# A graph network stack with convolution, relational and attention layers

A Trainium2 kernel in raw Bass, and a series of changes to it. Each change is traced through the code, then its result is given.

The kernel builds an adjacency matrix from the edge list and runs the layers L0a, L0b, a relational layer, L1, L2a, L2b and L3 over `NT` tiles of 128 nodes. For each dense stage the tensor engine transposes a tile into banks 0, 1 and 6 of `ps`, the scalar engine writes a high part, the vector engine subtracts to get a low part, and three products per block accumulate in banks 2 to 5. The attention layers also build score rows in PSUM, weigh the adjacency with a masked exponential, and divide by a row sum made with `ones_r`. The `sp` queue loads weights, bias rows and residual tiles, and `pool` builds constants and runs the indirect transfers. Semaphore counts per tile, block and column order all of this across the engines.

## The inputs

The reference program's inputs, by name, type and shape:

~~~text
x: float32 [1250, 768]
src: int32 [20000]
dst: int32 [20000]
edge_type_34: int32 [20000]
L0_gnn_W1: float32 [768, 768]
L0_gnn_b1: float32 [768]
L0_gnn_W2: float32 [768, 768]
L0_gnn_b2: float32 [768]
L1_gnn_W_rel: float32 [34, 768, 768]
L1_gnn_W_root: float32 [768, 768]
L1_gnn_b_rgcn: float32 [768]
L1_gnn_W_gcn: float32 [768, 768]
L1_gnn_b_gcn: float32 [768]
L2_gnn_W1: float32 [768, 768]
L2_gnn_att_src1: float32 [768]
L2_gnn_att_dst1: float32 [768]
L2_gnn_b1: float32 [768]
L2_gnn_W2: float32 [768, 768]
L2_gnn_att_src2: float32 [768]
L2_gnn_att_dst2: float32 [768]
L2_gnn_b2: float32 [768]
L3_gnn_W: float32 [768, 768]
L3_gnn_b: float32 [768]
~~~

## The kernel

This version passes the check below. Parts that the changes do not touch are left out, as marked.

~~~python
from contextlib import ExitStack
from types import SimpleNamespace
import concourse.bass as bass
from concourse import mybir
P = 128
F32 = mybir.dt.float32
F32R = mybir.dt.float32r
I32 = mybir.dt.int32
U16 = mybir.dt.uint16
BF16 = mybir.dt.bfloat16
ALU = mybir.AluOpType
ACT = mybir.ActivationFunctionType
AX = mybir.AxisListType
ds = bass.ds
FAR = 1.0e30
EPS = 1.0e-5
SLOPE = 0.2
QUAD = 4
def stage(sem, name, names):
    return SimpleNamespace(**{n: sem(f"{name}_{n}") for n in names.split()})
def gnn_stack(nc, A, out):
    x, src, dst, rel = A["x"], A["src"], A["dst"], A["edge_type_34"]
    N, D = x.shape
    E = src.shape[0]
    NR = A["L1_gnn_W_rel"].shape[0]
    KB = D // P
    KG = KB // 2
    HF = D // 2
    NT = -(-N // P)
    NP = NT * P
    EC = -(-E // P)
    ECP = -(-(EC + QUAD - 1) // QUAD) * QUAD
    EFULL = E // P
    ELAST = E - EFULL * P
    CH = NR + (E - 1) // P
    CH += CH % 2
    RC = CH + 1
    YROWS = ECP * P + P
    LASTROWS = N - (NT - 1) * P
    assert D % (2 * P) == 0 and NT % 2 == 0 and NR % 2 == 0 and KB == 6 and ELAST > 0
    x_state = nc.dram_tensor("x_state", (NP, D), F32).ap()
    h_table = nc.dram_tensor("h_table", (NP, D), F32).ap()
    records = nc.dram_tensor("records", (P * RC, 2), I32).ap()
    messages = nc.dram_tensor("messages", (YROWS, D), F32).ap()
    inv_table = nc.dram_tensor("inv_table", (NP * NR, 1), F32).ap()
    with ExitStack() as ctx:
        def sb(name, shape, dt):
            return ctx.enter_context(nc.sbuf_tensor(name, shape, dt))
        def sem(name):
            return ctx.enter_context(nc.semaphore(name))
# ... lines 51 to 76 left out
        ctl_half = sb("ctl_half", [1, 2], I32)
        ctl_quad = sb("ctl_quad", [1, NT + 1], I32)
        ctl_col = sb("ctl_col", [1, NT], I32)
        deg = sb("deg", [P, NT], F32)
        dinv = sb("dinv", [P, NT], F32)
        att = sb("att", [P, 2, NT], F32)
        att_two = sb("att_two", [P, 2, 1], F32)
        seg_max = sb("seg_max", [P, 2, NT], F32)
        stats = sb("stats", [P, 2, 6], F32)
        mv = sb("mv", [P, 5], F32)
        att_s, att_d = att[:, 0, :], att[:, 1, :]
        w_edge = w_index[:].bitcast(F32)
        n_small = NR + 6
        small = bias[:, 0:8 * n_small].rearrange("p (a n) -> p a n", a=8)
        smalli = bias[:, 8 * n_small:10 * n_small].bitcast(I32).rearrange("p (a n) -> p a n", a=2)
        inv_cnt = bias[:, 10 * n_small:10 * n_small + NT * NR].rearrange("p (t r) -> p t r", t=NT)
        w_b = xw[:].rearrange("p a t d -> p (a t d)")[:, 0:2 * KB * D].rearrange("p (a k d) -> p a k d", a=2, k=KB)
        w_slot = [w_a[:], w_b]
        y_part = xw[:, :, 0:QUAD, :]
# ... lines 96 to 128 left out
        ps = ctx.enter_context(nc.psum_tensor("ps", [P, 8, 512], F32))
        ps_flat = ps[:].rearrange("p b n -> p (b n)")
        turn_bank = (0, 1, 6)
        def turn_out(k):
            return ps[:, turn_bank[k // 2], (k % 2) * P:(k % 2 + 1) * P]
        def turn_group(g):
            return ps[:, turn_bank[g], 0:2 * P]
        def acc_out(u):
            return ps[:, 2 + 2 * u:4 + 2 * u, 0:HF]
        def halves(ap):
            return ap.rearrange("p (h n) -> p h n", h=2)
        LIST = ["L0a", "L0b"] + ["rel"] * NR + ["root", "L1", "L2a", "L2b", "L3"]
# ... lines 141 to 151 left out
        C = stage(sem, "adj", "self_hot hot mm evac turned copied inv root dinv chain")
        LN = stage(sem, "ln0", "land stat root norm act chain")
        STAGES = ("L0a", "L0b", "L1", "L2a", "L2b", "L3")
        T_sems = vars(stage(sem, "t", "copied turned high low mm ohigh ofree"))
        T = {n: SimpleNamespace(**T_sems, first=i * NT, last=(i + 1) * NT) for i, n in enumerate(STAGES)}
        SUM, NORM = "bias xin xadd xout ", "stat root norm act chain "
        G = {"L0a": stage(sem, "gL0a", "bias norm act"),
# ... lines 159 to 166 left out
        S = {n: stage(sem, "s" + n, "att_row pen best turned diag row z clip exp mask chain kept") for n in ("L2a", "L2b")}
        R = stage(sem, "rel", "addr got wgot wkept turned high low mm ybuf yout stored")
        y_store = [sem(f"y_store{u}") for u in range(2)]
        Q = stage(sem, "sum", "bias copied turned high low mm yhigh ylow ymm ofree")
        y_land = [sem(f"y_land{b}") for b in range(2)]
        block = ctx.enter_context(nc.Block())
        RESID = ("L0b", "L1", "L2b", "L3")
        BIAS = {"L0a": "L0_gnn_b1", "L0b": "L0_gnn_b2", "L1": "L1_gnn_b_gcn", "L2a": "L2_gnn_b1", "L2b": "L2_gnn_b2",
                "L3": "L3_gnn_b"}
        DENSE = {"L0a": "L0_gnn_W1", "L0b": "L0_gnn_W2", "root": "L1_gnn_W_root", "L1": "L1_gnn_W_gcn",
                 "L2a": "L2_gnn_W1", "L2b": "L2_gnn_W2", "L3": "L3_gnn_W"}
        QMAX = NT * (ECP // QUAD)
        BH = NT // 2
        def tile_pairs(eng, body):
            with eng.Fori(0, NT // 2 - 1) as i:
                for u in range(2):
                    body(2 * i + u, u, True, True)
            body(NT - 2, 0, True, False)
            body(NT - 1, 1, False, False)
        def bounds(eng, table, at, hi):
            return (eng.value_load(table[0:1, ds(at, 1)], min_val=0, max_val=hi),
                    eng.value_load(table[0:1, ds(at + 1, 1)], min_val=0, max_val=hi))
        def quads(eng, t):
            q0, q1 = bounds(eng, ctl_quad, t, QMAX)
            return q0, q1, eng.value_load(ctl_col[0:1, ds(t, 1)], min_val=0, max_val=EC - 1)
        def column(c0, q, q0, k, last=ECP - 1):
            return nc.s_assert_within(c0 + q * QUAD + k - q0 * QUAD, 0, last,
                                      skip_runtime_bounds_check_because="a tile's quads end within the padded columns")
        def tile_rows(ap, t):
            return ap[:, ds(t, 1), :].rearrange("p a d -> p (a d)")
        def score_row(t, which):
            return ps_flat[:, ds(t % 2 * (6 * 512) + which * 512, P)]
        @block.sync
        def _(sp):
            for a, v in enumerate((src, dst, rel)):
                sp.dma_start(stage_a[:, a, :], v[0:P * P].rearrange("(j i) -> j i", i=P)).then_inc(pre.rows, 16)
            sp.wait_ge(pre.pads, 1)
            for a, v in enumerate((src, dst, rel)):
                sp.dma_start(stage_b[0:EFULL - P, a, :], v[P * P:EFULL * P].rearrange("(j i) -> j i", i=P))\
                  .then_inc(pre.rows2, 16)
                sp.dma_start(stage_b[EFULL - P:EFULL - P + 1, a, 0:ELAST], v[EFULL * P:E].rearrange("(j i) -> j i", j=1))\
# ... lines 208 to 219 left out
            def half_weights(h, w):
                sp.dma_start(w_raw[:, 3 * h:3 * h + 3, :], w[3 * h * P:3 * (h + 1) * P, :].rearrange("(k p) d -> p k d", p=P))\
                  .then_inc(w_land[h], 16)
            def dense_weights(n, w):
                for h in range(2):
                    sp.wait_ge(w_low, 2 * n - 1 + h)
                    half_weights(h, w)
            def bias_row(name, signal, after, count):
                sp.wait_ge(after, count)
                sp.dma_start(bias[:], A[name].rearrange("(a d) -> a d", a=1).broadcast_to([P, D])).then_inc(signal, 16)
            def residual_tiles(n):
                g = G[n]
                def one(t, u, more, _):
                    sp.wait_ge(g.xout, 16 * t)
                    if n != "L3":
                        sp.wait_ge(g.norm, t)
                    sp.dma_start(xtile, x_state[ds(t * P, P), :]).then_inc(g.xin, 16)
                    sp.wait_ge(g.xadd, t + 1)
                    if n != "L3":
                        sp.dma_start(x_state[ds(t * P, P), :], xtile).then_inc(g.xout, 16)
                    elif more:
                        sp.dma_start(out[ds(t * P, P), :], xtile).then_inc(g.xout, 16)
                    else:
                        sp.dma_start(out[t * P:N, :], xtile[0:LASTROWS, :]).then_inc(g.xout, 16)
                    if n == "L0b":
                        sp.wait_ge(g.table, 16 * t)
                        sp.wait_ge(g.act, t + 1)
                        sp.dma_start(h_table[ds(t * P, P), :], tile_rows(h_act, t)).then_inc(g.table, 16)
                tile_pairs(sp, one)
                sp.wait_ge(g.xout, 16 * NT)
                if n == "L0b":
                    sp.wait_ge(g.table, 16 * NT)
            sp.wait_ge(pre.eq_done, 1)
            for h in range(2):
                half_weights(h, A[DENSE["L0a"]])
            sp.wait_ge(C.inv, NT)
            sp.dma_start(inv_table.rearrange("(t p r) a -> p t (r a)", p=P, r=NR), inv_cnt).then_inc(inv_store, 16)
            sp.wait_ge(x_copy, 16)
            sp.wait_ge(x_zero, 16)
            sp.wait_ge(y_zero, 16 * 2)
            sp.wait_ge(C.turned, NT)
            def first_norm(t, u, more, _):
                sp.wait_ge(LN.norm, t)
                sp.dma_start(xtile, x_state[ds(t * P, P), :]).then_inc(LN.land, 16)
            tile_pairs(sp, first_norm)
            sp.wait_ge(inv_store, 16)
            bias_row(BIAS["L0a"], G["L0a"].bias, C.dinv, 1)
            dense_weights(w_no["L0b"], A[DENSE["L0b"]])
            bias_row(BIAS["L0b"], G["L0b"].bias, G["L0a"].ofree, G["L0a"].last + 2)
            w_rel = A["L1_gnn_W_rel"]
            dense_weights(w_no["rel"], w_rel[0])
            residual_tiles("L0b")
            with sp.Fori(1, NR) as r:
# ... lines 273 to 276 left out
                      .then_inc(w_land[h], 16)
            dense_weights(w_no["root"], A[DENSE["root"]])
            bias_row("L1_gnn_b_rgcn", Q.bias, G["L0b"].ofree, G["L0b"].last + 2)
            sp.wait_ge(w_low, 2 * (w_no["root"] + 1))
            sp.wait_ge(R.stored, 1)
            with sp.Fori(0, NT) as t:
                q0, q1, c0 = quads(sp, t)
                with sp.Fori(q0, q1) as q:
                    for b in range(2):
                        j = column(c0, q, q0, 2 * b, ECP - 2)
                        sp.wait_ge(Q.ylow, q * QUAD + 2 * b + 2)
                        sp.dma_start(y_raw[b], messages[ds(j * P, 2 * P), :].rearrange("(a p) d -> p a d", p=P))\
                          .then_inc(y_land[b], 16)
            sp.wait_ge(Q.ofree, NT + 2)
            for h in range(2):
                half_weights(h, A[DENSE["L1"]])
            bias_row(BIAS["L1"], G["L1"].bias, Q.ofree, NT + 2)
            dense_weights(w_no["L2a"], A[DENSE["L2a"]])
            residual_tiles("L1")
            for n, last, nxt in (("L2a", "L1", "L2b"), ("L2b", "L2a", "L3")):
                sp.wait_ge(G[last].ofree, G[last].last + 2)
                if n == "L2a":
                    sp.wait_ge(G[last].norm, NT)
                for k, part in enumerate(("src", "dst")):
                    a = A[f"L2_gnn_att_{part}{1 if n == 'L2a' else 2}"]
                    sp.dma_start(att_rows[k], a.rearrange("(a d) -> a d", a=1).broadcast_to([P, D])).then_inc(S[n].att_row, 16)
                bias_row(BIAS[n], G[n].bias, T[n].ofree, T[n].last + 2)
                dense_weights(w_no[nxt], A[DENSE[nxt]])
                if n == "L2b":
                    sp.wait_ge(S[n].best, 2 * NT)
                    residual_tiles(n)
            bias_row(BIAS["L3"], G["L3"].bias, G["L2b"].ofree, G["L2b"].last + 2)
            sp.wait_ge(G["L2b"].norm, NT)
            residual_tiles("L3")
        @block.gpsimd
        def _(pool):
            pool.memset(stage_b, -1).then_inc(pre.pads, 1)
            pool.memset(agg_f, 0.0).then_inc(pre.zeros, 1)
            pool.memset(ident[:], 0.0).then_inc(pre.const, 1)
# ... lines 316 to 320 left out
            pool.iota(consts[:, 2:3], pattern=[[1, 1]], base=CH, channel_multiplier=RC,
                      allow_small_or_imprecise_dtypes=True).then_inc(pre.const, 1)
            pool.iota(iota_n[:], pattern=[[1, NP]], base=0, channel_multiplier=0,
                      allow_small_or_imprecise_dtypes=True).then_inc(pre.const, 1)
            pool.iota(node_of[:], pattern=[[P, NT]], base=0, channel_multiplier=1,
                      allow_small_or_imprecise_dtypes=True).then_inc(pre.const, 1)
            pool.iota(col_no, pattern=[[1, ECP]], base=0, channel_multiplier=0,
                      allow_small_or_imprecise_dtypes=True).then_inc(pre.const, 1)
            pool.iota(col_up, pattern=[[1, ECP]], base=1, channel_multiplier=0,
                      allow_small_or_imprecise_dtypes=True).then_inc(pre.const, 1)
            pool.iota(col_down, pattern=[[-1, ECP]], base=ECP, channel_multiplier=0,
                      allow_small_or_imprecise_dtypes=True).then_inc(pre.const, 1)
            pool.memset(w_index[:], 0).then_inc(pre.const, 1)
            pool.wait_ge(pre.const, 13)
# ... lines 335 to 345 left out
            def put(j, k, turn):
                pool.wait_ge(rec_slot[k], 16 * turn)
                pool.sem_inc(pool_turn, 1)
                pool.tensor_copy(rec_stage[:, k, :], rec_out[:, ds(j, 1), :].rearrange("p a w -> p (a w)"))\
                    .then_inc(pre.rec_copy, 1)
                pool.wait_ge(pre.rec_copy, j + 1)
                pool.sem_inc(pool_turn, 1)
                pool.indirect_dma_start(out=records, out_offset=bass.IndirectOffsetOnAxis(rec_stage[:, k, 0:1], 0),
                                        in_=rec_stage[:, k, 1:3], in_offset=None).then_inc(rec_slot[k], 16)
# ... lines 355 to 365 left out
            def gather(c, copied):
                pool.tensor_copy(gather_at[:], rec_in[:, ds(c, 1), 0:1].rearrange("p a w -> p (a w)")).then_inc(R.addr, 1)
                pool.tensor_copy(w_at[:], w_index[:, ds(c, 1)]).then_inc(R.addr, 1)
                pool.wait_ge(R.addr, copied)
                pool.sem_inc(pool_turn, 1)
                pool.indirect_dma_start(out=rows[:, 0, :], out_offset=None, in_=h_table,
                                        in_offset=bass.IndirectOffsetOnAxis(gather_at[:], 0)).then_inc(R.got, 16)
                pool.indirect_dma_start(out=w_got[:], out_offset=None, in_=inv_table,
                                        in_offset=bass.IndirectOffsetOnAxis(w_at[:], 0)).then_inc(R.wgot, 16)
# ... lines 375 to 402 left out
        def _(act):
            def split_high(n, slot, after, count):
                act.wait_ge(after, count)
                for h in range(2):
                    act.wait_ge(w_land[h], n * 16 + 16)
                    act.activation(w_slot[slot][:, 0, 3 * h:3 * h + 3, :], w_raw[:, 3 * h:3 * h + 3, :], ACT.Copy)\
                       .then_inc(w_high, 1)
            def turn_high(s, t, busy):
                for g in range(KG):
                    act.wait_ge(s.turned, KG * t + (g + 1))
                    if busy:
                        act.wait_ge(s.mm, KG * t + (g + 1 - KG))
                    act.activation(h_t[:, 0, 2 * g:2 * g + 2, :], turn_group(g).rearrange("p (k n) -> p k n", k=2), ACT.Copy)\
                       .then_inc(s.high, 1)
            def transform(n):
                s = T[n]
                turn_high(s, s.first, False)
                def one(t, u, more, _):
                    if more:
                        turn_high(s, t + (s.first + 1), True)
                    act.wait_ge(s.mm, KG * t + KG * (s.first + 1))
                    act.activation(halves(tile_rows(xw[:, 0], t)), acc_out(u), ACT.Copy,
                                   scale=dinv[:, ds(t, 1)] if n not in S else 1.0).then_inc(s.ohigh, 1)
                tile_pairs(act, one)
            def root_and_relu(s, t, root):
                if root:
                    act.wait_ge(s.stat, t + 1)
                    act.activation(mv[:, 2:3], mv[:, 1:2], ACT.Sqrt, bias=consts[:, 0:1]).then_inc(s.root, 1)
                act.wait_ge(s.norm, t + 1)
                act.activation(tile_rows(h_act, t), tile_rows(h_act, t), ACT.Relu).then_inc(s.act, 1)
            def agg_gcn(n):
                g = G[n]
                def high(t, busy):
                    for k in range(2):
                        if busy:
                            act.wait_ge(g.mm, 2 * t + (2 * g.first + k - 1))
                        act.activation(agg_w[:, 0, BH * k:BH * (k + 1), :], adj[:, BH * k:BH * (k + 1), ds(t * P, P)], ACT.Copy)\
                           .then_inc(g.high, 1)
                high(0, False)
                def one(t, u, more, _):
                    if more:
                        high(t + 1, True)
                    if n != "L3":
                        root_and_relu(g, t, n in RESID)
                tile_pairs(act, one)
            def agg_gat(n):
                g, s = G[n], S[n]
                act.wait_ge(T[n].ofree, T[n].last + 2)
                for k in range(2 * NT):
                    if k >= 2:
                        act.wait_ge(s.best, k - 1)
                    act.activation(pen[:, k % 2, :], adj[:, k // 2, (k % 2) * (NP // 2):(k % 2 + 1) * (NP // 2)], ACT.Relu,
                                   bias=consts[:, 1:2], scale=-FAR).then_inc(s.pen, 1)
                def weights(t, busy):
                    act.wait_ge(s.row, t + 1)
                    for k in range(2):
                        if busy:
                            act.wait_ge(g.low, 2 * t + (2 * g.first + k - 1))
                        for b in range(BH):
                            ins = act.activation(logit[k][:, b, :], score_row(t, 0), ACT.Identity,
                                                 bias=att_s[:, BH * k + b:BH * k + b + 1])
                        ins.then_inc(s.z, 1)
                    for k in range(2):
                        act.wait_ge(s.clip, 2 * t + (k + 1))
                        act.activation(logit[k], logit[k], ACT.Exp).then_inc(s.exp, 1)
                    for k in range(2):
                        act.wait_ge(s.mask, 2 * t + (k + 1))
                        if busy:
                            act.wait_ge(g.mm, 2 * t + (2 * g.first + k - 1))
                        act.activation(agg_w[:, 0, BH * k:BH * (k + 1), :], logit[k], ACT.Copy).then_inc(g.high, 1)
                act.wait_ge(s.turned, 1)
                weights(0, False)
                def one(t, u, more, _):
                    if more:
                        weights(t + 1, True)
                    root_and_relu(g, t, n in RESID)
                tile_pairs(act, one)
            act.wait_ge(pre.tile_ctl, 2)
            act.wait_ge(pre.const, 18)
            with act.Fori(0, NT) as t:
                q1 = act.value_load(ctl_quad[0:1, ds(t + 1, 1)], min_val=0, max_val=QMAX)
                act.wait_ge(C.mm, q1 * QUAD + 2)
                act.wait_ge(C.turned, t)
                act.activation(adj_t, ps_flat[:, 0:NP], ACT.Copy, accum_out=deg[:, ds(t, 1)]).then_inc(C.evac, 1)
                act.wait_ge(C.turned, t + 1)
                act.activation(adj[:, :, ds(t * P, P)], ps_flat[:, 3 * 512:3 * 512 + NP].rearrange("p (s d) -> p s d", d=P),
# ... lines 489 to 499 left out
            act.sem_inc(R.yout, 2)
            act.wait_ge(G["L0b"].mm, 2 * G["L0b"].last)
            turn_high(R, 0, False)
            with act.Fori(0, NR // 2) as i:
                for u in range(2):
# ... lines 505 to 507 left out
                    with act.Fori(c0, c1) as c:
# ... lines 509 to 511 left out
                        act.activation(rows[:, ds(c % 2 + 1, 1), :].rearrange("p a (h n) -> p (a h) n", h=2),
                                       ps[:, ds(c % 2 * 2 + 2, 2), 0:HF], ACT.Copy).then_inc(R.yout, 1)
            with act.Fori(0, NT) as t:
                for g in range(KG):
# ... lines 516 to 520 left out
                with act.Fori(q0, q1) as q:
                    for k in range(QUAD):
                        act.wait_ge(y_land[k // 2], q * 16 + 16)
                        act.wait_ge(Q.ymm, q * QUAD + (k + 1))
                        j = column(c0, q, q0, k)
                        act.activation(y_part[:, 0, k, :], y_raw[k // 2][:, k % 2, :], ACT.Copy,
                                       scale=w_edge[:, ds(j, 1)]).then_inc(Q.yhigh, 1)
            split_high(w_no["L1"], 0, Q.mm, KG * NT)
            transform("L1")
# ... lines 530 to 540 left out
        def _(dve):
            done = [0]
            def link(ins):
                done[0] += 1
                ins.then_inc(pre.chain, 1)
                dve.wait_ge(pre.chain, done[0])
            def split_low(n, slot):
                for h in range(2):
                    dve.wait_ge(w_high, n * 2 + (h + 1))
                    w = w_slot[slot]
                    dve.tensor_tensor(w[:, 1, 3 * h:3 * h + 3, :], w_raw[:, 3 * h:3 * h + 3, :],
                                      w[:, 0, 3 * h:3 * h + 3, :].bitcast(F32), ALU.subtract).then_inc(w_low, 1)
            def turn_low(s, t):
                for g in range(KG):
                    dve.wait_ge(s.high, KG * t + (g + 1))
                    dve.tensor_tensor(h_t[:, 1, 2 * g:2 * g + 2, :], turn_group(g).rearrange("p (k n) -> p k n", k=2),
                                      h_t[:, 0, 2 * g:2 * g + 2, :].bitcast(F32), ALU.subtract).then_inc(s.low, 1)
            def transform(n):
                s = T[n]
                def copy(t, u):
                    dve.tensor_copy(rows[:, u, :], tile_rows(h_act, t)).then_inc(s.copied, 1)
# ... lines 562 to 565 left out
                def one(t, u, more, _):
                    if more:
                        dve.wait_ge(s.turned, KG * t + KG * s.first)
                        copy(t + 1, 1 - u)
                        turn_low(s, t + (s.first + 1))
                    dve.wait_ge(s.ohigh, t + (s.first + 1))
                    ins = dve.scalar_tensor_tensor(
                        halves(tile_rows(xw[:, 1], t)), acc_out(u), 1.0 if n in S else dinv[:, ds(t, 1)],
                        halves(tile_rows(xw[:, 0], t).bitcast(F32)), ALU.mult, ALU.subtract)
                    if n in S:
                        dve.wait_ge(S[n].kept, t)
                        dve.sem_inc(dve_turn, 1)
                        for k in range(2):
                            ins = dve.tensor_tensor_reduce(halves(agg_flat[:, k * D:(k + 1) * D]), acc_out(u), halves(att_rows[k]),
                                                           1.0, 0.0, ALU.mult, ALU.add, att_two[:, k, :])
                    ins.then_inc(s.ofree, 1)
                    if n in S:
                        dve.wait_ge(s.ofree, t + (s.first + 3))
                        dve.tensor_copy(att[:, :, ds(t, 1)], att_two[:]).then_inc(S[n].kept, 1)
                if n == STAGES[0]:
                    dve.sem_inc(s.ofree, 2)
                tile_pairs(dve, one)
            def normalize(s, t, chain, wait_chain):
                dve.bn_stats(stats[:, 0, :], xtile[:, 0:HF])
                dve.bn_stats(stats[:, 1, :], xtile[:, HF:D]).then_inc(s.chain, 1)
                dve.wait_ge(s.chain, wait_chain + 1)
                dve.sem_inc(dve_turn, 1)
                dve.bn_aggr(mv[:, 0:2], stats[:].rearrange("p a b -> p (a b)")).then_inc(s.stat, 1)
                dve.wait_ge(s.root, t + 1)
                dve.reciprocal(mv[:, 3:4], mv[:, 2:3]).then_inc(s.chain, 1)
                dve.wait_ge(s.chain, wait_chain + 2)
                dve.wait_ge(s.stat, t + 1)
                dve.tensor_scalar(tile_rows(h_act, t), xtile, mv[:, 0:1], mv[:, 3:4], ALU.subtract, ALU.mult)\
                   .then_inc(s.norm, 1)
            def finish(n, t, u):
                g = G[n]
                dve.wait_ge(g.mm, 2 * t + 2 * (g.first + 1))
                scale = dinv[:, ds(t, 1)]
                if n in S:
                    dve.reciprocal(mv[:, 4:5], ps[:, 2 + 2 * u, HF:HF + 1]).then_inc(g.chain, 1)
                    dve.wait_ge(g.chain, (3 * t if n in RESID else t) + 1)
                    scale = mv[:, 4:5]
                ins = dve.scalar_tensor_tensor(halves(tile_rows(h_act, t)), acc_out(u), scale, halves(bias[:]),
                                               ALU.mult, ALU.add)
                ins.then_inc(g.ofree, 1)
                if n not in RESID:
                    dve.wait_ge(g.ofree, t + (g.first + 3))
                    dve.sem_inc(g.norm, 1)
                    return
                dve.wait_ge(g.ofree, t + (g.first + 3))
                dve.wait_ge(g.xin, t * 16 + 16)
                dve.tensor_tensor(xtile, xtile, tile_rows(h_act, t), ALU.add).then_inc(g.xadd, 1)
# ... lines 618 to 620 left out
            def agg_gcn(n):
                g = G[n]
                def low(t):
                    for k in range(2):
                        dve.wait_ge(g.high, 2 * t + (2 * g.first + k + 1))
                        b = slice(BH * k, BH * (k + 1))
                        dve.tensor_tensor(agg_w[:, 1, b, :], adj[:, b, ds(t * P, P)], agg_f[:, 0, b, :], ALU.subtract)\
                           .then_inc(g.low, 1)
# ... lines 629 to 632 left out
                def one(t, u, more, _):
                    if more:
                        low(t + 1)
                    finish(n, t, u)
                tile_pairs(dve, one)
            def agg_gat(n):
                g, s = G[n], S[n]
                for k in range(2 * NT):
                    at = slice((k % 2) * (NP // 2), (k % 2 + 1) * (NP // 2))
                    a = att_s[:, k // 2:k // 2 + 1]
                    dve.wait_ge(s.pen, k + 1)
                    if k < 2:
                        dve.wait_ge(T[n].ofree, T[n].last + 2)
                        dve.tensor_scalar(low_best[:, at], pen[:, k % 2, :], a, None, ALU.subtract).then_inc(s.best, 1)
                    else:
                        dve.wait_ge(s.best, k - 1)
                        dve.scalar_tensor_tensor(low_best[:, at], pen[:, k % 2, :], a, low_best[:, at],
                                                 ALU.subtract, ALU.min).then_inc(s.best, 1)
                dve.wait_ge(s.turned, 1)
                link(dve.tensor_reduce(seg_max[:, 0, :], ps_flat[:, 0:NP].rearrange("p (t s) -> p t s", s=P), AX.X, ALU.min))
                link(dve.tensor_tensor(seg_max[:, 0, :], att_d, seg_max[:, 0, :], ALU.subtract))
                link(dve.scalar_tensor_tensor(seg_max[:, 1, :], seg_max[:, 0, :], SLOPE, seg_max[:, 0, :], ALU.mult, ALU.max))
                def diagonals(t):
                    dve.tensor_scalar(diag[:, 0:P], ident[:], att_d[:, ds(t, 1)], None, ALU.mult)
                    dve.tensor_scalar(diag[:, P:2 * P], ident[:], seg_max[:, 1, ds(t, 1)], None, ALU.mult).then_inc(s.diag, 1)
                def weights(t):
                    for k in range(2):
                        dve.wait_ge(s.z, 2 * t + (k + 1))
                        dve.scalar_tensor_tensor(logit[k], logit[k], SLOPE, logit[k], ALU.mult, ALU.max).then_inc(s.chain, 1)
                    for k in range(2):
                        dve.wait_ge(s.chain, 4 * t + (k + 1))
                        dve.tensor_tensor(logit[k], logit[k], score_row(t, 1).unsqueeze(1).broadcast_to([P, BH, P]),
                                          ALU.subtract).then_inc(s.chain, 1)
                    for k in range(2):
                        dve.wait_ge(s.chain, 4 * t + (k + 3))
                        dve.tensor_scalar(logit[k], logit[k], 0.0, None, ALU.min).then_inc(s.clip, 1)
                    for k in range(2):
                        dve.wait_ge(s.exp, 2 * t + (k + 1))
                        dve.tensor_tensor(logit[k], logit[k], adj[:, BH * k:BH * (k + 1), ds(t * P, P)], ALU.mult)\
                           .then_inc(s.mask, 1)
                    for k in range(2):
                        dve.wait_ge(g.high, 2 * t + (2 * g.first + k + 1))
                        b = slice(BH * k, BH * (k + 1))
                        dve.tensor_tensor(agg_w[:, 1, b, :], logit[k], agg_f[:, 0, b, :], ALU.subtract).then_inc(g.low, 1)
                diagonals(0)
                weights(0)
                dve.wait_ge(s.row, 1)
                diagonals(1)
                dve.wait_ge(g.bias, 16)
                def one(t, u, more, two):
                    if more:
                        weights(t + 1)
                    if two:
                        dve.wait_ge(s.row, t + 2)
                        diagonals(t + 2)
                    finish(n, t, u)
                tile_pairs(dve, one)
# ... lines 690 to 798 left out
            def first_norm(t, u, more, _):
                dve.wait_ge(LN.land, t * 16 + 16)
                normalize(LN, t, None, 2 * t)
# ... lines 802 to 822 left out
            with dve.Fori(0, NT) as t:
# ... lines 824 to 836 left out
                dve.tensor_tensor(halves(tile_rows(h_act, t)), ps[:, ds(t % 2 * 2 + 2, 2), 0:HF], halves(bias[:]), ALU.add)\
                   .then_inc(Q.ofree, 1)
            dve.wait_ge(Q.ofree, NT + 2)
            split_low(w_no["L1"], 0)
            transform("L1")
# ... lines 842 to 855 left out
        def _(pe):
            def turn(s, tile):
                for g in range(KG):
                    for k in (2 * g, 2 * g + 1):
                        ins = pe.transpose(turn_out(k), tile[:, k * P:(k + 1) * P], ident[:])
                    ins.then_inc(s.turned, 1)
            def products(s, t, g, w, acc, stop):
                pe.wait_ge(s.low, KG * t + (g + 1))
                for k in (2 * g, 2 * g + 1):
                    for a, b in ((0, 0), (0, 1), (1, 0)):
                        for h in range(2):
                            ins = pe.matmul(acc(h), h_t[:, a, k, :], w[:, b, k, h * HF:(h + 1) * HF],
                                            start=(k == 0 and a == 0 and b == 0),
                                            stop=(stop and k == KB - 1 and a == 1), skip_group_check=True)
                ins.then_inc(s.mm, 1)
            def transform(n):
                s = T[n]
                pe.wait_ge(w_low, 2 * (w_no[n] + 1))
                pe.wait_ge(s.copied, s.first + 1)
                turn(s, rows[:, 0, :])
                def one(t, u, more, _):
                    for g in range(KG):
                        if g == 0:
                            pe.wait_ge(s.ofree, t + (s.first + 1))
                        products(s, t + s.first, g, w_a, lambda h: ps[:, 2 + 2 * u + h, 0:HF], True)
                        if g == 0 and more:
                            pe.wait_ge(s.copied, t + (s.first + 2))
                            pe.wait_ge(s.low, KG * t + KG * (s.first + 1))
                            turn(s, rows[:, 1 - u, :])
                tile_pairs(pe, one)
            def aggregate(n):
                g = G[n]
                gat = n in S
                def rows_of_scores(t):
                    pe.wait_ge(S[n].diag, t + 1)
                    for which in range(2):
                        ins = pe.matmul(score_row(t, which), ones[:], diag[:, which * P:(which + 1) * P], start=True, stop=True)
                    ins.then_inc(S[n].row, 1)
                if gat:
                    s = S[n]
                    pe.wait_ge(s.best, 2 * NT)
                    for t in range(NT):
                        ins = pe.transpose(ps_flat[:, t * P:(t + 1) * P], low_best[:, t * P:(t + 1) * P], ident[:])
                    ins.then_inc(s.turned, 1)
                    rows_of_scores(0)
                def one(t, u, more, _):
                    if gat and more:
                        rows_of_scores(t + 1)
                    for k in range(2):
                        pe.wait_ge(g.low, 2 * t + (2 * g.first + k + 1))
                        if k == 0:
                            pe.wait_ge(g.ofree, t + (g.first + 1))
                        for b in range(BH * k, BH * (k + 1)):
                            for a, c in ((0, 0), (0, 1), (1, 0)):
                                first, last = b == 0 and a == 0 and c == 0, b == NT - 1 and a == 1
                                for h in range(2):
                                    ins = pe.matmul(ps[:, 2 + 2 * u + h, 0:HF], agg_w[:, a, b, :],
                                                    xw[:, c, b, h * HF:(h + 1) * HF], start=first, stop=last,
                                                    skip_group_check=True)
                                if gat and c == 0:
                                    ins = pe.matmul(ps[:, 2 + 2 * u, HF:HF + 2], agg_w[:, a, b, :], ones_r[:],
                                                    start=False, stop=last, skip_group_check=True)
                        ins.then_inc(g.mm, 1)
                tile_pairs(pe, one)
            pe.wait_ge(pre.const, 18)
            pe.wait_ge(pre.floats, 3)
            for a in range(3):
                pe.transpose(ps[:, 0, a * P:(a + 1) * P], float_a[:, a, :], ident[:])
                ins = pe.transpose(ps[:, 1, a * 32:(a + 1) * 32], float_b[:, a, :], ident[0:32, 0:32])
            ins.then_inc(pre.turned, 1)
            pe.wait_ge(pre.extremes, 1)
            pe.transpose(ps[0:2 * NT, 2, 0:P], small[:, 0, 0:2 * NT], ident[:]).then_inc(pre.extremes_turned, 1)
            pe.wait_ge(pre.best, 1)
            pe.matmul(ps[0:1, 3, 0:2 * NT], small[0:2 * NT, 1, 0:1], ident[0:2 * NT, 0:2 * NT], start=True, stop=True)\
              .then_inc(pre.row, 1)
            pe.wait_ge(pre.tot, 1)
            own = small[:, 3, 0:NR]
            pe.matmul(ps[:, 4, 0:NR], before[:], own, start=True, stop=True, skip_group_check=True)
            pe.matmul(ps[:, 4, 64:64 + NR], ones[:], own, start=True, stop=True, skip_group_check=True).then_inc(pre.prefix, 1)
            cuts = [(0, 512), (512, 1024), (1024, NP + NR)]
            pe.wait_ge(pre.rec_ready, 1)
            pe.sem_inc(C.mm, 2)
            with pe.Fori(0, NT) as t:
                pe.wait_ge(C.self_hot, t + 1)
                pe.wait_ge(C.evac, t)
                pe.wait_ge(C.inv, t)
                for lo, hi in cuts:
                    pe.matmul(ps_flat[:, lo:hi], ident_bf[:], self_hot[:, lo:hi], start=True, stop=False, skip_group_check=True)
                pe.sem_inc(pe_turn, 1)
                q0, q1 = bounds(pe, ctl_quad, t, QMAX)
                with pe.Fori(q0, q1) as q:
                    for k in range(QUAD):
                        pe.wait_ge(C.hot, q * QUAD + (k + 1))
                        for lo, hi in cuts:
                            ins = pe.matmul(ps_flat[:, lo:hi], oh[:, k % 2, 0:P], oh[:, k % 2, P + lo:P + hi],
                                            start=False, stop=True, skip_group_check=True)
                        ins.then_inc(C.mm, 1)
                pe.wait_ge(C.evac, t + 1)
# ... lines 954 to 961 left out
            aggregate("L0b")
            def rel_acc(c):
                return lambda h: ps[:, ds(c % 2 * 2 + (2 + h), 1), 0:HF]
            pe.wait_ge(R.got, 16)
            turn(R, rows[:, 0, :])
            with pe.Fori(0, NR // 2) as i:
                for u in range(2):
                    r = 2 * i + u
                    pe.wait_ge(w_low, r * 2 + 2 * (w_no["rel"] + 1))
                    pe.sem_inc(pe_turn, 1)
                    c0, c1 = bounds(pe, ctl_rel, r, CH)
                    with pe.Fori(c0, c1) as c:
                        pe.wait_ge(R.yout, c + 1)
                        products(R, c, 0, w_slot[u], rel_acc(c), True)
                        pe.wait_ge(R.got, c * 16 + 32)
                        pe.wait_ge(R.low, c * KG + KG)
                        turn(R, rows[:, 0, :])
                        products(R, c, 1, w_slot[u], rel_acc(c), True)
                        products(R, c, 2, w_slot[u], rel_acc(c), True)
# ... lines 981 to 983 left out
            pe.wait_ge(w_low, 2 * (w_no["root"] + 1))
            pe.sem_inc(Q.ymm, QUAD)
            with pe.Fori(0, NT) as t:
                pe.wait_ge(Q.copied, t + 1)
                pe.wait_ge(Q.low, KG * t)
                turn(Q, rows[:, 0, :])
                pe.wait_ge(Q.ofree, t + 1)
                for g in range(KG):
                    products(Q, t, g, w_a, rel_acc(t), False)
                pe.sem_inc(pe_turn, 1)
                q0, q1 = bounds(pe, ctl_quad, t, QMAX)
                with pe.Fori(q0, q1) as q:
                    for k in range(QUAD):
                        pe.wait_ge(Q.ylow, q * QUAD + (k + 1 + QUAD))
                        for b in range(2):
                            for h in range(2):
                                ins = pe.matmul(rel_acc(t)(h), agg_w[:, 0, k, :], y_part[:, b, k, h * HF:(h + 1) * HF],
                                                start=False, stop=True, skip_group_check=True)
                        ins.then_inc(Q.ymm, 1)
# ... lines 1003 to 1010 left out
def kernel(**inputs):
# ... lines 1012 to 1016 left out
    for name, value in inputs.items():
        a = np.ascontiguousarray(value)
        arrays[f"in_{name}"] = a
        args[name] = nc.dram_tensor(f"in_{name}", a.shape, mybir.dt.from_np(a.dtype), kind="ExternalInput").ap()
    shape = inputs["x"].shape
    out = nc.dram_tensor("out_0", shape, F32, kind="ExternalOutput").ap()
# ... lines 1023 to 1026 left out
~~~

## The check

Each version is built for the chip and then run in the instruction-level simulator with its race detector on. The run must end, and the outputs must be finite and agree with the reference within bounds. A version can fail by a data race (a PSUM bank conflict among them), a semaphore race, a deadlock, NaN or inf, wrong values, a read of memory that it has not written, or a refusal by the build. The simulator fills memory that was never written with NaN and refuses most reads of bytes that still belong to an earlier tile.

## Change 1, to the kernel above

~~~diff
--- before.py
+++ after.py
@@ -83,7 +83,7 @@
         att_two = sb("att_two", [P, 2, 1], F32)
         seg_max = sb("seg_max", [P, 2, NT], F32)
         stats = sb("stats", [P, 2, 6], F32)
-        mv = sb("mv", [P, 5], F32)
+        mv = sb("mv", [P, 4], F32)
         att_s, att_d = att[:, 0, :], att[:, 1, :]
         w_edge = w_index[:].bitcast(F32)
         n_small = NR + 6
@@ -230,9 +230,10 @@
             def residual_tiles(n):
                 g = G[n]
                 def one(t, u, more, _):
-                    sp.wait_ge(g.xout, 16 * t)
+                    stored = 16 * t
                     if n != "L3":
                         sp.wait_ge(g.norm, t)
+                    sp.wait_ge(g.xout, stored)
                     sp.dma_start(xtile, x_state[ds(t * P, P), :]).then_inc(g.xin, 16)
                     sp.wait_ge(g.xadd, t + 1)
                     if n != "L3":
@@ -242,8 +243,8 @@
                     else:
                         sp.dma_start(out[t * P:N, :], xtile[0:LASTROWS, :]).then_inc(g.xout, 16)
                     if n == "L0b":
+                        sp.wait_ge(g.act, t + 1)
                         sp.wait_ge(g.table, 16 * t)
-                        sp.wait_ge(g.act, t + 1)
                         sp.dma_start(h_table[ds(t * P, P), :], tile_rows(h_act, t)).then_inc(g.table, 16)
                 tile_pairs(sp, one)
                 sp.wait_ge(g.xout, 16 * NT)
@@ -260,6 +261,7 @@
             sp.wait_ge(C.turned, NT)
             def first_norm(t, u, more, _):
                 sp.wait_ge(LN.norm, t)
+                sp.wait_ge(LN.land, 16 * t)
                 sp.dma_start(xtile, x_state[ds(t * P, P), :]).then_inc(LN.land, 16)
             tile_pairs(sp, first_norm)
             sp.wait_ge(inv_store, 16)
@@ -285,6 +287,7 @@
                     for b in range(2):
                         j = column(c0, q, q0, 2 * b, ECP - 2)
                         sp.wait_ge(Q.ylow, q * QUAD + 2 * b + 2)
+                        sp.wait_ge(y_land[b], 16 * q)
                         sp.dma_start(y_raw[b], messages[ds(j * P, 2 * P), :].rearrange("(a p) d -> p a d", p=P))\
                           .then_inc(y_land[b], 16)
             sp.wait_ge(Q.ofree, NT + 2)
@@ -602,9 +605,9 @@
                 dve.wait_ge(g.mm, 2 * t + 2 * (g.first + 1))
                 scale = dinv[:, ds(t, 1)]
                 if n in S:
-                    dve.reciprocal(mv[:, 4:5], ps[:, 2 + 2 * u, HF:HF + 1]).then_inc(g.chain, 1)
+                    dve.reciprocal(mv[:, 3:4], ps[:, 2 + 2 * u, HF:HF + 1]).then_inc(g.chain, 1)
                     dve.wait_ge(g.chain, (3 * t if n in RESID else t) + 1)
-                    scale = mv[:, 4:5]
+                    scale = mv[:, 3:4]
                 ins = dve.scalar_tensor_tensor(halves(tile_rows(h_act, t)), acc_out(u), scale, halves(bias[:]),
                                                ALU.mult, ALU.add)
                 ins.then_inc(g.ofree, 1)
@@ -914,7 +917,7 @@
                                                     skip_group_check=True)
                                 if gat and c == 0:
                                     ins = pe.matmul(ps[:, 2 + 2 * u, HF:HF + 2], agg_w[:, a, b, :], ones_r[:],
-                                                    start=False, stop=last, skip_group_check=True)
+                                                    start=first, stop=last, skip_group_check=True)
                         ins.then_inc(g.mm, 1)
                 tile_pairs(pe, one)
             pe.wait_ge(pre.const, 18)
~~~

The change puts the reciprocal of `finish` in `mv[:, 3:4]`, starts the `ones_r` matmul with `start=first`, and adds or reorders waits on `sp`. Two things are to be checked: whether `mv[:, 3:4]` is never overwritten between its writing and its last read in `normalize` or `finish`, and whether sums in `ps[:, 2 + 2 * u, 0:HF]` keep accumulating past the `ones_r` matmul.

Column 3 of `mv` now has two writers on the vector engine: the reciprocal in `normalize` and the one in `finish`. The count `(3 * t if n in RESID else t) + 1` gives each L2b tile three `g.chain` increments, one from `finish` and two from `normalize`, so each tile runs both. `normalize` ends with the `tensor_scalar` that reads `mv[:, 3:4]` and increments only `s.norm`.

At `body(NT - 1, 1, False, False)` neither `weights` nor `diagonals` precedes `finish`, whose reciprocal waits only on `g.mm`. Those matmuls need `g.ofree` at `g.first + NT`, which tile `NT - 3` supplies, and `g.low` from `weights(NT - 1)`; both precede the normalization of tile `NT - 2`. The Trainium skill (VectorE: DVE Perf Modes) lets an instruction that is not held start before earlier ones finish. The reciprocal overwrites column 3 with that read unordered: a data race.

The `ones_r` matmul is a second fault: its start clears the written bits of columns 0 to 383 too. That spoils values, which are compared only after the run, so the race is met first.

Verdict: it fails with a data race.

Result: the version failed with a data race.

~~~text
RaceCondition: Single-core race (core 0)
WRITE(mv) without proper synchronization with prior op READ(mv) which is DVE instruction #2646, but this WRITE is only synchronized with DVE instructions through #2645.
Prior Instruction I-5089 : DVE TensorScalarPtr wait:S[gL2b_stat]>=9 out=[dt.float32@h_act_set+6144:[[7680, 128], [1, 768]]] in=[dt.float32@rows_set+1536:[[2304, 128], [1, 768]], dt.float32@mv_set:[[4, 128], [1, 1]], dt.float32@mv_set+3:[[4, 128], [1, 1]]] op0=AluOpType.subtract reverse0=False op1=AluOpType.mult reverse1=False apply_transpose=False is_tensor_scalar_addr=False is_scalar_tensor_tensor=False is_tensor_tensor_scan=False negate_second_output=False  update:S[gL2b_norm]++1
[cut]
~~~

## Change 2, to the kernel above

~~~diff
--- before.py
+++ after.py
@@ -195,7 +195,7 @@
         def tile_rows(ap, t):
             return ap[:, ds(t, 1), :].rearrange("p a d -> p (a d)")
         def score_row(t, which):
-            return ps_flat[:, ds(t % 2 * (6 * 512) + which * 512, P)]
+            return ps_flat[:, ds(7 * 512 + t % 2 * (2 * P) + which * P, P)]
         @block.sync
         def _(sp):
             for a, v in enumerate((src, dst, rel)):
@@ -230,9 +230,9 @@
             def residual_tiles(n):
                 g = G[n]
                 def one(t, u, more, _):
-                    sp.wait_ge(g.xout, 16 * t)
                     if n != "L3":
                         sp.wait_ge(g.norm, t)
+                    sp.wait_ge(g.xout, 16 * t)
                     sp.dma_start(xtile, x_state[ds(t * P, P), :]).then_inc(g.xin, 16)
                     sp.wait_ge(g.xadd, t + 1)
                     if n != "L3":
@@ -242,8 +242,8 @@
                     else:
                         sp.dma_start(out[t * P:N, :], xtile[0:LASTROWS, :]).then_inc(g.xout, 16)
                     if n == "L0b":
+                        sp.wait_ge(g.act, t + 1)
                         sp.wait_ge(g.table, 16 * t)
-                        sp.wait_ge(g.act, t + 1)
                         sp.dma_start(h_table[ds(t * P, P), :], tile_rows(h_act, t)).then_inc(g.table, 16)
                 tile_pairs(sp, one)
                 sp.wait_ge(g.xout, 16 * NT)
~~~

The change places all four score rows of `score_row` in bank 7 of `ps` and swaps two pairs of waits in `residual_tiles`. Two things are to be checked: whether all reads of tile `t`'s score rows end before `rows_of_scores(t + 1)` writes that bank, and whether the scalar engine's reads of `score_row(t, 0)` never coincide with the vector engine's reads of `score_row(t, 1)`.

In `weights(t)` the vector engine waits for `s.z` at `2 * t + 1` and `2 * t + 2`, the scalar engine's two groups of reads of `score_row(t, 0)`. Its own two subtractions of `score_row(t, 1)` raise `s.chain` to `4 * t + 3` and `4 * t + 4`, and each count is waited for before the `ALU.min` step of the same `k`. Only after `weights(t)` does it issue `diagonals(t + 1)`, which raises `s.diag` to `t + 2`. `rows_of_scores(t + 1)` waits for that count, so every read of tile `t` has ended when bank 7 is written.

Both `s.z` waits precede the first subtraction, so the scalar engine has left the bank by then. Its next reads wait for `s.row` at `t + 2`, which follows the write just placed after the subtractions. The two engines' reads never coincide.

The four rows start at columns 0, 128, 256 and 384 of bank 7, filling its 512; the open accumulations are in banks 2 to 5, which a start in bank 7 does not clear. Each swapped pair of waits still stands whole before its transfer.

Verdict: it passes the check.

Result: the version passed the check.

## Change 3, to the kernel above

~~~diff
--- before.py
+++ after.py
@@ -242,8 +242,8 @@
                     else:
                         sp.dma_start(out[t * P:N, :], xtile[0:LASTROWS, :]).then_inc(g.xout, 16)
                     if n == "L0b":
+                        sp.wait_ge(g.act, t + 1)
                         sp.wait_ge(g.table, 16 * t)
-                        sp.wait_ge(g.act, t + 1)
                         sp.dma_start(h_table[ds(t * P, P), :], tile_rows(h_act, t)).then_inc(g.table, 16)
                 tile_pairs(sp, one)
                 sp.wait_ge(g.xout, 16 * NT)
@@ -285,6 +285,7 @@
                     for b in range(2):
                         j = column(c0, q, q0, 2 * b, ECP - 2)
                         sp.wait_ge(Q.ylow, q * QUAD + 2 * b + 2)
+                        sp.wait_ge(y_land[b], 16 * q)
                         sp.dma_start(y_raw[b], messages[ds(j * P, 2 * P), :].rearrange("(a p) d -> p a d", p=P))\
                           .then_inc(y_land[b], 16)
             sp.wait_ge(Q.ofree, NT + 2)
@@ -914,7 +915,7 @@
                                                     skip_group_check=True)
                                 if gat and c == 0:
                                     ins = pe.matmul(ps[:, 2 + 2 * u, HF:HF + 2], agg_w[:, a, b, :], ones_r[:],
-                                                    start=False, stop=last, skip_group_check=True)
+                                                    start=first, stop=last, skip_group_check=True)
                         ins.then_inc(g.mm, 1)
                 tile_pairs(pe, one)
             pe.wait_ge(pre.const, 18)
~~~

The change swaps the `g.act` and `g.table` waits, adds a wait on `y_land[b]`, and gives the `ones_r` matmul `start=first`. Two things are to be checked: whether partial sums in `ps[:, 2 + 2 * u, 0:HF]` keep accumulating past the `ones_r` matmul in the same bank, and whether the `y_land[b]` wait counts only loads already issued.

`KB == 6` makes `D` 768 and `HF` 384. The `h == 0` sum lies in columns 0 to 383 of bank `2 + 2 * u`, and the `ones_r` matmul writes columns 384 and 385 of that same 512-column bank. `first` holds for `b == 0, a == 0, c == 0`. In that step the two feature matmuls start their banks, and then the `ones_r` matmul, now also with `start=first`, starts bank `2 + 2 * u` again.

The Trainium skill (PSUM — Partial Sum Buffer) states that such a start clears the written bits of the whole bank in the quadrants written, leaving the data. The next matmul, `(a, c) = (0, 1)` with `start=False`, finds clear bits under columns 0 to 383 and overwrites. The product of the high parts for source block 0 is lost, while its weight remains in the divisor. Half of the columns summed in L2a and L2b lose that term in every tile with weight on that block.

`act.wait_ge(y_land[k // 2], q * 16 + 16)` shows load `q` completing `16 * (q + 1)`, so `16 * q` counts only earlier loads, and that wait is met.

Verdict: it gives wrong values.

Result: the version gave wrong values.

~~~text
output 0 (1250, 768): relative error 3.809e-02 (under 2e-2 is asked for); farthest at (1096, 363): -1.9600739479064941 for -0.5363392233848572
~~~
